# A change to a kernel

A Trainium2 kernel in Tile for eight cores. Each change is traced through the code before it is run; then its result is given, and at the end why.

## The inputs

From the reference program:

~~~python
kernel_name = 'mk_seq_preln_d1_jaxref_r8_8495e8'
~~~

The reference program's inputs, by name, type and shape, before any split over the cores:

~~~text
L0_attn_x: bfloat16 [4, 1024, 256]
L0_attn_z: bfloat16 [4, 256, 256]
L0_attn_W_bc: bfloat16 [128, 256]
L0_attn_W_dt: bfloat16 [256, 64]
L0_attn_b_dt: bfloat16 [256]
L0_attn_A_log: bfloat16 [256, 32]
L0_attn_D_param: bfloat16 [256]
L0_ffn_conv_w: bfloat16 [256, 2]
L0_ffn_Wq: bfloat16 [256, 128]
L0_ffn_Wk: bfloat16 [256, 128]
L0_ffn_Wv: bfloat16 [256, 256]
L0_ffn_Wg: bfloat16 [256, 256]
L0_ffn_router_w: bfloat16 [16, 16, 2]
L0_ffn_Wout: bfloat16 [256, 256]
~~~

## The kernel

This version passes the check below. Lines that stand in the diff are not repeated here, as marked.

~~~python
import math
from contextlib import ExitStack
import concourse.bass as bass
from concourse import mybir
F32 = mybir.dt.float32
BF = mybir.dt.bfloat16
HF = mybir.dt.float16
OP = mybir.AluOpType
ACT = mybir.ActivationFunctionType
AX = mybir.AxisListType
ENG = mybir.EngineType
GROUPS = [list(range(8))]
EPS = 1e-5
NG = 32
ZP = 128
def input_shard_spec():
    return {
        "L0_attn_x": (("core_a", "core_b"), None, None),
        "L0_attn_W_dt": ("hbm", None),
        "L0_attn_b_dt": ("hbm",),
        "L0_attn_A_log": ("hbm", None),
        "L0_attn_D_param": ("hbm",),
    }
def kernel(tc, ins, outs):
    nc = tc.nc
    V, S, G, T = nc.vector, nc.scalar, nc.gpsimd, nc.tensor
    out = outs[0]
    x = ins["L0_attn_x"]
    with ExitStack() as st:
        P = st.enter_context(tc.tile_pool(name="cst", bufs=1))
        PS = st.enter_context(tc.tile_pool(name="ps", bufs=1, space=bass.MemoryType.PSUM))
        early = st.enter_context(ExitStack())
        F = early.enter_context(tc.tile_pool(name="front", bufs=1))
        L = early.enter_context(tc.tile_pool(name="loop", bufs=3))
# ... lines 35 to 60 stand in the diff
        wdt = F.tile([128, 64], BF, name="wdt")
        alog = F.tile([32, 128], BF, name="alog")
        bdr = F.tile([128, 2, 128], BF, name="bdr")
        nc.sync.dma_start(out=wbc[:], in_=ins["L0_attn_W_bc"][:, :])
        nc.scalar.dma_start(out=wdt[:], in_=ins["L0_attn_W_dt"][:, :])
        for j in range(4):
            (nc.sync if j % 2 == 0 else nc.scalar).dma_start(
                out=xb[:, 2 * j : 2 * j + 2], in_=xr[:, 2 * j : 2 * j + 2]
            )
        nc.scalar.dma_start(
            out=bdr[:, 0], in_=ins["L0_attn_b_dt"][:].unsqueeze(0).broadcast_to([128, 128])
        )
        nc.sync.dma_start(
            out=alog[:], in_=ins["L0_attn_A_log"][:, :].flatten().rearrange("(g p) -> g p", p=128)
        )
# ... lines 76 to 85 stand in the diff
        G.memset(zer[:], 0.0)
        for t in (idb, idf):
            G.memset(t[:], 0.0)
            G.affine_select(
                out=t[:], in_=t[:], compare_op=OP.not_equal, fill=1.0, base=0,
# ... lines 91 to 96 stand in the diff
        G.memset(sel[:], 1.0)
        G.affine_select(
            out=sel[:], in_=sel[:], compare_op=OP.is_ge, fill=0.0, base=0,
            pattern=[[-32, 4]], channel_multiplier=1,
        )
        G.affine_select(
            out=sel[:], in_=sel[:], compare_op=OP.is_ge, fill=0.0, base=31,
            pattern=[[32, 4]], channel_multiplier=-1,
        )
        NW = 4
        ws_ = [F.tile([128, 1026], HF, name=f"w{i}") for i in range(NW)]
        for i in range(NW):
            G.memset(ws_[i][:, 0:1], 0.0)
        idr = F.tile([128, 32, 4, 32], HF, name="idr")
        def fill_idr(eng, i, n):
            o_ = idr[:, i : i + n].rearrange("p g d n -> p (g d) n")
            i_ = idh[:, 4 * i : 4 * i + 4 * n].unsqueeze(2).broadcast_to([128, 4 * n, 32])
            (eng.copy if eng is S else eng.tensor_copy)(out=o_, in_=i_)
        fill_idr(G, 0, 4)
        wsum = F.tile([128, 1], F32, name="wsum")
        V.tensor_reduce(out=wsum[:], in_=wbc[:], axis=AX.X, op=OP.add)
        V.tensor_scalar(out=wsum[:], in0=wsum[:], scalar1=1.0 / 256, scalar2=None, op0=OP.mult)
# ... lines 119 to 125 stand in the diff
        T.transpose(pw[0:64, 0:128], wdt[:], idb[:])
        wdtT = F.tile([64, 128], F32, name="wdtT")
        V.tensor_copy(out=wdtT[:], in_=pw[0:64, 0:128])
        for k in range(2):
            T.transpose(pc[:, 512 + 128 * k : 640 + 128 * k], wcf[:, 128 * k : 128 * k + 128], idf[:])
        for k in range(2):
            T.matmul(
                pc[:, 128 * k : 128 * k + 128], wcf[0:64, 128 * k : 128 * k + 128], wdtT[:],
                start=True, stop=True,
            )
        wall = F.tile([128, 2, 2, 192], HF, name="wall")
        ptv = pc[:, 512:768].rearrange("p (k n) -> p k n", k=2)[:, :, 64:128]
# ... lines 138 to 145 stand in the diff
                out=wrep[:, k],
                in_=wall[:, k // 2, k % 2, 128:192].rearrange("p (s n) -> p s n", s=2)
                .unsqueeze(2).broadcast_to([128, 2, 4, 32]),
            )
        pk = PS.tile([128, 2, 1024], BF, name="pk", tag="p0")
        xT = F.tile([128, 2, 1024], BF, name="xT")
        for c in range(8):
            for k in range(2):
                T.transpose(pk[:, k, 128 * c : 128 * c + 128], xb[:, c, 128 * k : 128 * k + 128], idb[:])
            if c % 2 == 1:
                S.copy(out=xT[:, :, 128 * (c - 1) : 128 * (c + 1)], in_=pk[:, :, 128 * (c - 1) : 128 * (c + 1)])
        T.transpose(pw[:, 1024:1056], alog[:], idb[0:32, 0:32])
# ... lines 158 to 174 stand in the diff
            n = 0
            for a in range(2):
                for k in range(2):
                    T.matmul(
                        o, xT[:, k, 128 * c : 128 * c + 128], wall[:, a, k], start=(n == 0), stop=(n == 3),
                        skip_group_check=True,
                    )
                    n += 1
        pB = pair(0, "pB")
        for r in range(2):
            for k in range(4):
                T.matmul(
                    pB[:, 512 * r : 512 * r + 512], wrep[:, k, 0].rearrange("p c n -> p (c n)"),
                    xT[:, k % 2, 512 * r : 512 * r + 512], start=(k == 0), stop=(k == 3),
                )
        def pdv(c, lo, hi):
            return pd[c // 4][:, (c // 2) % 2, 192 * (c % 2) + lo : 192 * (c % 2) + hi]
        zd = F.tile([128, 8, 128], F32, name="zd")
        d32 = F.tile([128, 8, 128], F32, name="d32")
        xcr = F.tile([128, 8, 128], F32, name="xcr")
        dth = F.tile([128, 8, 128], HF, name="dth")
        duh = F.tile([128, 8, 128], HF, name="duh")
        S.preload_act_table(ACT.Softplus)
        for h in range(2):
            for c in range(4 * h, 4 * h + 4):
                V.scalar_tensor_tensor(
                    out=zd[:, c], in0=pdv(c, 0, 128), scalar=rstd[:, c : c + 1], in1=bdr[:, 0],
                    op0=OP.mult, op1=OP.add,
# ... lines 203 to 210 stand in the diff
        bct = F.tile([128, 8, 64], F32, name="bct")
        tab = F.tile([128, 2, 1024], HF, name="tab")
        ptr_ = pair(1, "ptr", HF)
        dtT = F.tile([128, 1024], HF, name="dtT")
        duT = F.tile([128, 1024], HF, name="duT")
        for h in range(2):
            cs = slice(4 * h, 4 * h + 4)
            V.tensor_copy(out=dth[:, cs], in_=d32[:, cs])
            V.tensor_tensor(out=duh[:, cs], in0=d32[:, cs], in1=xcr[:, cs], op=OP.mult)
            for c in range(4 * h, 4 * h + 4):
                T.transpose(ptr_[:, 128 * c : 128 * c + 128], dth[:, c], idh[:])
            for c in range(4 * h, 4 * h + 4):
                T.transpose(ptr_[:, 1024 + 128 * c : 1152 + 128 * c], duh[:, c], idh[:])
            V.tensor_copy(out=dtT[:, 512 * h : 512 * h + 512], in_=ptr_[:, 512 * h : 512 * h + 512])
            V.tensor_copy(out=duT[:, 512 * h : 512 * h + 512], in_=ptr_[:, 1024 + 512 * h : 1536 + 512 * h])
        S.copy(out=tab[:, 0], in_=pB[:])
        for i in range(2):
            S.copy(
# ... lines 229 to 234 stand in the diff
            nc.sync.dma_start(
                out=dubs[g][:], in_=duT[4 * g : 4 * g + 4].unsqueeze(1).broadcast_to([4, 32, 1024])
            )
        npb = [0]
        def bcast(src, g, name):
            pb = pair((3, 2, 1)[npb[0] % 3], name)
            npb[0] += 1
            for r in range(2):
                T.matmul(
                    pb[:, 512 * r : 512 * r + 512], idr[:, g].rearrange("p d n -> p (d n)"),
                    src[:, 512 * r : 512 * r + 512], start=True, stop=True,
                )
            return pb
        def decay(g):
            pb = bcast(dtT, g, "pb")
            ats[g] = L.tile([128, 1024], HF, name="at")
            S.activation(ats[g][:], pb[:], ACT.Exp, scale=aneg[:, g : g + 1])
        def inject(g):
            G.tensor_tensor(out=ws_[g % NW][:, 1:1025], in0=tab[:, 0], in1=dubs[g][:], op=OP.mult)
        def scan(g):
            kt = L.tile([128, 1024], HF, name="kt")
            V.tensor_tensor_scan(
                out=kt[:], data0=ws_[g % NW][:, 0:1024], data1=ats[g][:], initial=0.0, op0=OP.add, op1=OP.mult
            )
            z = L.tile([128, 1024], HF, name="z")
            zs[g] = z
            zp = ZP if g < NG - 2 else 0
            V.tensor_tensor(out=z[:, zp:], in0=kt[:, zp:], in1=tab[:, 1, zp:], op=OP.mult)
            if zp:
                G.tensor_tensor(out=z[:, 0:zp], in0=kt[:, 0:zp], in1=tab[:, 1, 0:zp], op=OP.mult)
        load_du(1)
        load_du(2)
        fill_idr(G, 4, 4)
        decay(0)
        pdu = bcast(duT, 0, "pdu")
        V.tensor_tensor(out=ws_[0][:, 1:1025], in0=pdu[:], in1=tab[:, 0], op=OP.mult)
        pC = pair(0, "pC")
        for r in range(2):
            for k in range(4):
                T.matmul(
                    pC[:, 512 * r : 512 * r + 512], wrep[:, k, 1].rearrange("p c n -> p (c n)"),
                    xT[:, k % 2, 512 * r : 512 * r + 512], start=(k == 0), stop=(k == 3),
                )
        S.copy(out=tab[:, 1], in_=pC[:])
        inject(1)
        decay(1)
        yp = pair(0, "yp")
        for r in range(2):
            T.matmul(
                yp[:, 512 * r : 512 * r + 512], zer[:, 0:128], zer[:], start=True, stop=False, skip_group_check=True
# ... lines 285 to 318 stand in the diff
            if g + 2 < NG:
                decay(g + 2)
                inject(g + 2)
            scan(g)
            own(g)
            for c in range(8):
                ol = slice(128 * c + 4 * g, 128 * c + 4 * g + 4)
                T.matmul(
                    yp[:, ol], zs[g][:, 128 * c : 128 * c + 128], sel[:], start=False, stop=False,
                    skip_group_check=True,
                )
# ... lines 330 to 351 stand in the diff
            )
# ... lines 353 to 597 stand in the diff
~~~

## The check

Each version is built for the chip and then run in the instruction-level simulator with its race detector on. The run must end, and the outputs must be finite and agree with the reference within bounds. A version can fail by a data race, a semaphore race, a deadlock, NaN or inf, wrong values, a read of memory that it has not written, or a refusal by the build. The simulator fills memory that was never written with NaN and refuses most reads of bytes that still belong to an earlier tile. Tile gives a tile its slot at its first write; tiles of one tag take their slots in the order in which the code first writes them, while other ready work may be reordered; a deadlock over slots is found when the kernel is built.

## Change 1, to the kernel above

~~~diff
--- before.py
+++ after.py
@@ -35,26 +35,38 @@
         st.enter_context(tc.manual_schedule(engines={ENG.PE, ENG.Activation, ENG.DVE, ENG.Pool, ENG.SP}))
         def pair(i, name, dt=F32):
             return PS.tile([128, 1024 if dt == F32 else 2048], dt, name=name, tag=f"p{i}")
-        def rsqrt(out_, var_, n, name):
-            v = P.tile([128, n], F32, name=f"v_{name}")
-            y = P.tile([128, n], F32, name=f"y_{name}")
-            a = P.tile([128, n], F32, name=f"a_{name}")
+        def rsqrt_steps(pool, out_, var_, n, name):
+            v = pool.tile([128, n], F32, name=f"v_{name}")
+            y = pool.tile([128, n], F32, name=f"y_{name}")
+            a = pool.tile([128, n], F32, name=f"a_{name}")
             i32 = mybir.dt.int32
             V.tensor_scalar(out=v[:], in0=var_, scalar1=EPS, scalar2=None, op0=OP.add)
+            yield
             V.tensor_scalar(
                 out=a[:].bitcast(i32), in0=v[:].bitcast(i32), scalar1=1, scalar2=None,
                 op0=OP.logical_shift_right,
             )
+            yield
             V.tensor_scalar(
                 out=y[:].bitcast(i32), in0=a[:].bitcast(i32), scalar1=-1, scalar2=0x5F3759DF,
                 op0=OP.mult, op1=OP.add,
             )
+            yield
             for it in range(2):
                 V.tensor_tensor(out=a[:], in0=y[:], in1=y[:], op=OP.mult)
+                yield
                 V.scalar_tensor_tensor(out=a[:], in0=a[:], scalar=-0.5, in1=v[:], op0=OP.mult, op1=OP.mult)
+                yield
                 V.scalar_tensor_tensor(
                     out=out_ if it == 1 else y[:], in0=a[:], scalar=1.5, in1=y[:], op0=OP.add, op1=OP.mult
                 )
+                yield
+        def rsqrt(*args):
+            for _ in rsqrt_steps(*args):
+                pass
+        yrecv = P.tile([128, 8, 128], F32, name="yrecv")
+        PIECES = ((0, 2), (2, 3), (3, 4))
+        evs = [P.tile([128, 8, 256 * (b - a)], BF, name=f"ev{a}") for a, b in PIECES]
         xb = P.tile([128, 8, 256], BF, name="xb")
         xr = x[0].rearrange("(c p) d -> p c d", p=128)
         wbc = F.tile([128, 256], BF, name="wbc")
@@ -76,10 +88,6 @@
         nc.sync.dma_start(
             out=bdr[:, 1], in_=ins["L0_attn_D_param"][:].unsqueeze(0).broadcast_to([128, 128])
         )
-        def kload(name, key, n):
-            t = P.tile([128, 2, n], BF, name=name)
-            nc.sync.dma_start(out=t[:], in_=ins[key][:, :].rearrange("(k p) n -> p k n", p=128))
-            return t
         idb = F.tile([128, 128], BF, name="idb")
         idf = P.tile([128, 128], F32, name="idf")
         zer = F.tile([128, 512], HF, name="zer")
@@ -91,6 +99,9 @@
                 pattern=[[-1, 128]], channel_multiplier=1,
             )
         off = (V.partition_id() % 2) * 128
+        off_g = (G.partition_id() % 2) * 128
+        off_s = (S.partition_id() % 2) * 128
+        S.preload_act_table_set("natural_log_exp_and_others")
         idh = P.tile([128, 128], HF, name="idh")
         V.tensor_copy(out=idh[:], in_=idb[:])
         sel = P.tile([128, 4], HF, name="sel")
@@ -119,7 +130,7 @@
         wcf = F.tile([128, 256], F32, name="wcf")
         V.tensor_scalar(out=wcf[:], in0=wbc[:], scalar1=wsum[:], scalar2=None, op0=OP.subtract)
         warm = pair(3, "warm")
-        for i in range(10):
+        for i in range(5):
             T.matmul(warm[:, 0:512], zer[:, 0:128], zer[:], start=True, stop=True)
         pw = pair(1, "pw", BF)
         pc = pair(2, "pc")
@@ -138,8 +149,26 @@
         pcv = pc[:, 0:256].rearrange("p (k n) -> p k n", k=2)
         S.copy(out=wall[:, 0, :, 128:192], in_=ptv)
         S.copy(out=wall[:, 0, :, 0:128], in_=pcv)
+        st6 = F.tile([128, 8, 6], F32, name="st6")
+        mv = F.tile([128, 8, 2], F32, name="mv")
+        v8 = F.tile([128, 8], F32, name="v8")
+        lv = F.tile([128, 8], F32, name="lv")
+        rstd = P.tile([128, 8], F32, name="rstd")
+        r2 = F.tile([128, 8], F32, name="r2")
+        std = F.tile([128, 8], F32, name="std")
+        nmean = F.tile([128, 8], F32, name="nmean")
+        def stats(cs):
+            for c in cs:
+                V.bn_stats(out=st6[:, c], in_=xb[:, c])
+                if c:
+                    V.bn_aggr(out=mv[:, c - 1], in_=st6[:, c - 1])
+        stats((0, 1, 2, 3))
         V.tensor_tensor(out=wall[:, 1, :, 0:128], in0=pcv, in1=wall[:, 0, :, 0:128], op=OP.subtract)
         V.tensor_tensor(out=wall[:, 1, :, 128:192], in0=ptv, in1=wall[:, 0, :, 128:192], op=OP.subtract)
+        stats((4, 5, 6, 7))
+        V.bn_aggr(out=mv[:, 7], in_=st6[:, 7])
+        V.tensor_scalar(out=v8[:], in0=mv[:, :, 1], scalar1=EPS, scalar2=None, op0=OP.add)
+        V.tensor_scalar(out=nmean[:], in0=mv[:, :, 0], scalar1=-1.0, scalar2=None, op0=OP.mult)
         wrep = F.tile([128, 4, 2, 4, 32], HF, name="wrep")
         for k in range(4):
             G.tensor_copy(
@@ -158,17 +187,9 @@
         aneg = P.tile([128, 32], F32, name="aneg")
         S.activation(aneg[:], pw[:, 1024:1056], ACT.Exp)
         S.mul(out=aneg[:], in_=aneg[:], mul=-1.0)
-        st6 = F.tile([128, 8, 6], F32, name="st6")
-        mv = F.tile([128, 8, 2], F32, name="mv")
-        rstd = P.tile([128, 8], F32, name="rstd")
-        r2 = F.tile([128, 8], F32, name="r2")
-        nmean = F.tile([128, 8], F32, name="nmean")
-        for c in range(8):
-            V.bn_stats(out=st6[:, c], in_=xb[:, c])
-            V.bn_aggr(out=mv[:, c], in_=st6[:, c])
-        rsqrt(rstd[:], mv[:, :, 1], 8, "ln1")
-        V.tensor_tensor(out=r2[:], in0=rstd[:], in1=rstd[:], op=OP.mult)
-        V.tensor_scalar(out=nmean[:], in0=mv[:, :, 0], scalar1=-1.0, scalar2=None, op0=OP.mult)
+        S.activation(lv[:], v8[:], ACT.Ln)
+        S.activation(rstd[:], lv[:], ACT.Exp, scale=-0.5)
+        S.activation(r2[:], lv[:], ACT.Exp, scale=-1.0)
         pd = [PS.tile([128, 2, 512], F32, name=f"pd{i}", tag=f"p{2 + i}") for i in range(2)]
         for c in range(8):
             o = pd[c // 4][:, (c // 2) % 2, 192 * (c % 2) : 192 * (c % 2) + 192]
@@ -203,8 +224,8 @@
                 )
             S.activation(d32[:, 4 * h : 4 * h + 4], zd[:, 4 * h : 4 * h + 4], ACT.Softplus)
         for c in range(8):
-            V.tensor_scalar(
-                out=xcr[:, c], in0=xb[:, c, bass.ds(off, 128)], scalar1=nmean[:, c : c + 1],
+            G.tensor_scalar(
+                out=xcr[:, c], in0=xb[:, c, bass.ds(off_g, 128)], scalar1=nmean[:, c : c + 1],
                 scalar2=r2[:, c : c + 1], op0=OP.add, op1=OP.mult,
             )
         S.preload_act_table(ACT.Exp)
@@ -229,6 +250,9 @@
                 out=bct[:, 4 * i : 4 * i + 4].rearrange("p (b c) n -> p b c n", b=2),
                 in_=pd[i][:, :, 0:384].rearrange("p b (c n) -> p b c n", c=2)[:, :, :, 128:192],
             )
+        cc = st.enter_context(
+            tc.collective(replica_groups=GROUPS, shared_outs=[yrecv[:]] + [e[:] for e in evs], sems=4)
+        )
         dubs, ats, zs = {}, {}, {}
         def load_du(g):
             dubs[g] = L.tile([128, 1024], HF, name="dub", bufs=4)
@@ -285,34 +309,82 @@
             )
         xce = F.tile([128, 8, 128], F32, name="xce")
         due = F.tile([128, 8, 128], F32, name="due")
+        xst = F.tile([128, 8, 128], F32, name="xst")
         gbc = F.tile([128, 8, 32], F32, name="gbc")
         gt_ = F.tile([128, 8], F32, name="gt_")
         def own(step):
             if step == 0:
                 V.tensor_tensor(out=gbc[:], in0=bct[:, :, 0:32], in1=bct[:, :, 32:64], op=OP.mult)
                 V.tensor_reduce(out=gt_[:], in_=gbc[:], axis=AX.X, op=OP.add)
+                V.tensor_tensor(out=std[:], in0=v8[:], in1=rstd[:], op=OP.mult)
             elif 1 <= step < 5:
                 cs = slice(2 * step - 2, 2 * step)
                 G.tensor_tensor(out=due[:, cs], in0=d32[:, cs], in1=xcr[:, cs], op=OP.mult)
             elif 5 <= step < 9:
                 for c in (2 * step - 10, 2 * step - 9):
                     S.mul(out=due[:, c], in_=due[:, c], mul=gt_[:, c : c + 1])
-                    S.activation(
-                        xce[:, c], xb[:, c, bass.ds(off_s, 128)], ACT.Identity, bias=nmean[:, c : c + 1]
-                    )
+                    S.mul(out=xce[:, c], in_=xcr[:, c], mul=v8[:, c : c + 1])
             elif 9 <= step < 13:
                 cs = slice(2 * step - 18, 2 * step - 16)
                 G.tensor_tensor(
                     out=xce[:, cs], in0=xce[:, cs], in1=bdr[:, 1].unsqueeze(1).broadcast_to([128, 2, 128]),
                     op=OP.mult,
                 )
+                for c in (2 * step - 18, 2 * step - 17):
+                    S.mul(out=xst[:, c], in_=xb[:, c, bass.ds(off_s, 128)], mul=std[:, c : c + 1])
             elif 13 <= step < 21:
                 c = step - 13
                 sl = slice(128 * c, 128 * c + 128)
-                T.matmul(yp[:, sl], idf[:], due[:, c], start=False, stop=False, skip_group_check=True)
-                T.matmul(yp[:, sl], idf[:], xce[:, c], start=False, stop=False, skip_group_check=True)
-        off_s = (S.partition_id() % 2) * 128
-        wk = wv = None
+                for t in (due, xce, xst):
+                    T.matmul(yp[:, sl], idf[:], t[:, c], start=False, stop=False, skip_group_check=True)
+        wk = P.tile([128, 2, 128], BF, name="wk")
+        wv = P.tile([128, 2, 256], BF, name="wv")
+        wq = P.tile([128, 2, 128], BF, name="wq")
+        wg = P.tile([128, 2, 256], BF, name="wg")
+        wo = P.tile([128, 2, 256], BF, name="wo")
+        rw = P.tile([128, 256, 2], BF, name="rw")
+        cwb = P.tile([128, 2, 2], BF, name="cwb")
+        cwf = P.tile([128, 2, 2], F32, name="cwf")
+        wgp = P.tile([128, 2, 16, 16], BF, name="wgp")
+        wkr = P.tile([128, 4, 2, 128], HF, name="wkr")
+        wkl = P.tile([128, 4, 2, 128], HF, name="wkl")
+        rc = P.tile([128, 3, 64, 4], F32, name="rc")
+        rs = P.tile([128, 3, 64, 4], F32, name="rs")
+        xr_ = P.tile([128, 3, 32, 2, 4], F32, name="xr_")
+        mask = P.tile([128, 4, 4, 16], F32, name="mask")
+        def wload(t, key):
+            nc.sync.dma_start(out=t[:], in_=ins[key][:, :].rearrange("(k p) n -> p k n", p=128))
+        def load_ffn_a():
+            wload(wk, "L0_ffn_Wk")
+            wload(wv, "L0_ffn_Wv")
+            nc.sync.dma_start(
+                out=rw[:].rearrange("p d r -> p (d r)"),
+                in_=ins["L0_ffn_router_w"][:, :, :].flatten().unsqueeze(0).broadcast_to([128, 512]),
+            )
+            nc.sync.dma_start(out=cwb[:], in_=ins["L0_ffn_conv_w"][:, :].rearrange("(k p) r -> p k r", p=128))
+        def load_ffn_b():
+            wload(wq, "L0_ffn_Wq")
+            wload(wg, "L0_ffn_Wg")
+            wop = ins["L0_ffn_Wout"][:, :].rearrange("(h e) n -> e h n", e=16)
+            for k in range(2):
+                nc.sync.dma_start(out=wo[:, k], in_=wop[8 * k : 8 * k + 8])
+        def prep_steps():
+            S.copy(out=cwf[:], in_=cwb[:])
+            yield
+            S.copy(out=wkr[:, 0], in_=wk[:])
+            yield
+            for k in range(2):
+                S.copy(out=wgp[:, k], in_=wg[:, k].rearrange("p (h e) -> p e h", e=16))
+                yield
+            wk3 = wk[:].rearrange("p k (h i) -> p (k h) i", i=4)
+            for dl in range(3):
+                for i in range(4):
+                    ang = (dl + 1) / 10000.0 ** (i / 4.0)
+                    S.mul(out=rc[:, dl, :, i], in_=wk3[:, :, i], mul=math.cos(ang))
+                    yield
+                    S.mul(out=rs[:, dl, :, i], in_=wk3[:, :, i], mul=math.sin(ang))
+                    yield
+        prep = prep_steps()
         for g in range(NG):
             if g + 3 < NG:
                 load_du(g + 3)
@@ -330,22 +402,12 @@
             if 1 <= g and 8 + 4 * (g - 1) < 32:
                 fill_idr(S, 8 + 4 * (g - 1), 4)
             if g == 2:
-                wk = kload("wk", "L0_ffn_Wk", 128)
-                wv = kload("wv", "L0_ffn_Wv", 256)
-                rw = P.tile([128, 256, 2], BF, name="rw")
-                nc.sync.dma_start(
-                    out=rw[:].rearrange("p d r -> p (d r)"),
-                    in_=ins["L0_ffn_router_w"][:, :, :].flatten().unsqueeze(0).broadcast_to([128, 512]),
-                )
+                load_ffn_a()
             if g == 4:
-                wq = kload("wq", "L0_ffn_Wq", 128)
-                wg = kload("wg", "L0_ffn_Wg", 256)
-                wo = kload("wo", "L0_ffn_Wout", 256)
-                cw = P.tile([128, 256, 2], BF, name="cw")
-                nc.sync.dma_start(
-                    out=cw[:].rearrange("p d r -> p (d r)"),
-                    in_=ins["L0_ffn_conv_w"][:, :].flatten().unsqueeze(0).broadcast_to([128, 512]),
-                )
+                load_ffn_b()
+            if g >= 12:
+                for _ in range(2):
+                    next(prep, None)
         for r in range(2):
             T.matmul(
                 yp[:, 512 * r : 512 * r + 512], zer[:, 0:128], zer[:], start=False, stop=True, skip_group_check=True
@@ -353,245 +415,312 @@
         S.preload_act_table(ACT.Silu)
         ysend = P.tile([128, 8, 128], F32, name="ysend")
         for c in range(8):
-            V.scalar_tensor_tensor(
-                out=ysend[:, c], in0=yp[:, 128 * c : 128 * c + 128], scalar=rstd[:, c : c + 1],
-                in1=xb[:, c, bass.ds(off, 128)], op0=OP.mult, op1=OP.add,
-            )
+            o_, i_ = ysend[:, c], yp[:, 128 * c : 128 * c + 128]
+            if c % 2 == 0:
+                V.tensor_scalar(out=o_, in0=i_, scalar1=rstd[:, c : c + 1], scalar2=None, op0=OP.mult)
+            else:
+                S.mul(out=o_, in_=i_, mul=rstd[:, c : c + 1])
+        inc = cc.remote_dma_broadcast_einops(
+            yrecv[:], ysend[:], remote_sem=cc.sems[0], rearrange="R P S F -> S P R F"
+        )
+        cc.wait_inc(cc.sems[0], inc, acquire=[yrecv[:]])
+        x1 = yrecv[:].rearrange("p (l f) d -> p l (f d)", l=4)
         early.close()
         Q = st.enter_context(tc.tile_pool(name="tail", bufs=1, reuse_waits="tile"))
-        yrecv = Q.tile([128, 8, 128], F32, name="yrecv")
-        evs = [Q.tile([128, 8, 512], BF, name=f"ev{i}") for i in range(2)]
-        cc = st.enter_context(
-            tc.collective(replica_groups=GROUPS, shared_outs=[yrecv[:], evs[0][:], evs[1][:]], sems=3)
-        )
-        inc = cc.remote_dma_broadcast_einops(
-            yrecv[:], ysend[:], remote_sem=cc.sems[0], rearrange="R P S F -> S P R F"
-        )
-        cc.wait_inc(cc.sems[0], inc, acquire=[yrecv[:]])
-        x1 = yrecv[:].rearrange("p (l f) d -> p l (f d)", l=4)
-        rot = P.tile([128, 3, 2, 4], F32, name="rot")
+        BK = [pair(i, f"bk{i}") for i in range(4)]
+        def bank(i):
+            return BK[i // 2][:, 512 * (i % 2) : 512 * (i % 2) + 512]
+        for _ in range(34):
+            T.matmul(bank(4), idh[:], wv[:].rearrange("p k n -> p (k n)"), start=True, stop=True)
+        for _ in prep:
+            pass
         for dl in range(3):
-            for i in range(4):
-                ang = (dl + 1) / 10000.0 ** (i / 4.0)
-                G.memset(rot[:, dl, 0, i : i + 1], math.cos(ang))
-                G.memset(rot[:, dl, 1, i : i + 1], math.sin(ang))
-        BK = [pair(i, f"bk{i}") for i in range(4)]
-        def bank(i, name):
-            return BK[i // 2][:, 512 * (i % 2) : 512 * (i % 2) + 512]
-        wkr = Q.tile([128, 4, 2, 128], HF, name="wkr")
-        wkl = Q.tile([128, 4, 2, 128], HF, name="wkl")
-        G.tensor_copy(out=wkr[:, 0], in_=wk[:])
-        for dl in range(3):
-            xc = Q.tile([128, 32, 2, 4], F32, name=f"xc{dl}", tag="xc")
-            xs_ = Q.tile([128, 32, 2, 4], F32, name=f"xs{dl}", tag="xs")
-            cb = rot[:, dl, 0].unsqueeze(1).broadcast_to([128, 64, 4])
-            sb = rot[:, dl, 1].unsqueeze(1).broadcast_to([128, 64, 4])
-            wk3 = wk[:].rearrange("p k (h i) -> p (k h) i", i=4)
-            G.tensor_tensor(out=xc[:].rearrange("p h r i -> p (h r) i"), in0=wk3, in1=cb, op=OP.mult)
-            G.tensor_tensor(out=xs_[:].rearrange("p h r i -> p (h r) i"), in0=wk3, in1=sb, op=OP.mult)
-            xr_ = Q.tile([128, 32, 2, 4], F32, name=f"xr{dl}", tag="xr")
-            G.tensor_tensor(out=xr_[:, :, 0], in0=xc[:, :, 0], in1=xs_[:, :, 1], op=OP.add)
-            G.tensor_tensor(out=xr_[:, :, 1], in0=xc[:, :, 1], in1=xs_[:, :, 0], op=OP.subtract)
-            xf = xr_[:].rearrange("p h r i -> p (h r i)")
+            c4 = rc[:, dl].rearrange("p (h r) i -> p h r i", r=2)
+            s4 = rs[:, dl].rearrange("p (h r) i -> p h r i", r=2)
+            G.tensor_tensor(out=xr_[:, dl, :, 0], in0=c4[:, :, 0], in1=s4[:, :, 1], op=OP.add)
+            G.tensor_tensor(out=xr_[:, dl, :, 1], in0=c4[:, :, 1], in1=s4[:, :, 0], op=OP.subtract)
+            xf = xr_[:, dl].rearrange("p h r i -> p (h r i)")
             hf = wkr[:, dl + 1].rearrange("p k n -> p (k n)")
-            G.tensor_copy(out=hf, in_=xf)
+            S.copy(out=hf, in_=xf)
             G.tensor_tensor(out=wkl[:, dl + 1].rearrange("p k n -> p (k n)"), in0=xf, in1=hf, op=OP.subtract)
+        G.memset(mask[:], 0.0)
+        for l in range(4):
+            G.memset(mask[:, l, 0 : l + 1], 1.0)
         rd = Q.tile([128, 256], F32, name="rd")
         V.tensor_tensor(out=rd[:], in0=rw[:, :, 0], in1=rw[:, :, 1], op=OP.subtract)
         wvr = Q.tile([128, 2, 256], F32, name="wvr")
         V.tensor_tensor(out=wvr[:], in0=wv[:], in1=rd[:].unsqueeze(1).broadcast_to([128, 2, 256]), op=OP.mult)
         wdf = Q.tile([128, 2, 16], F32, name="wdf")
+        wvm = Q.tile([128, 32], F32, name="wvm")
+        wv3 = wv[:].rearrange("p k (h e) -> p (k h) e", e=16)
+        V.tensor_reduce(out=wvm[:], in_=wv3, axis=AX.X, op=OP.add)
         V.tensor_reduce(
             out=wdf[:].rearrange("p k h -> p (k h)"),
             in_=wvr[:].rearrange("p k (h e) -> p (k h) e", e=16), axis=AX.X, op=OP.add,
         )
+        V.tensor_scalar(out=wvm[:], in0=wvm[:], scalar1=1.0 / 16, scalar2=None, op0=OP.mult)
         wd = Q.tile([128, 2, 16], HF, name="wd")
         V.tensor_copy(out=wd[:], in_=wdf[:])
-        wvm = Q.tile([128, 32], F32, name="wvm")
-        wv3 = wv[:].rearrange("p k (h e) -> p (k h) e", e=16)
-        V.tensor_reduce(out=wvm[:], in_=wv3, axis=AX.X, op=OP.add)
-        V.tensor_scalar(out=wvm[:], in0=wvm[:], scalar1=1.0 / 16, scalar2=None, op0=OP.mult)
-        wvc = Q.tile([128, 2, 256], HF, name="wvc")
-        V.tensor_tensor(
-            out=wvc[:].rearrange("p k (h e) -> p (k h) e", e=16), in0=wv3,
-            in1=wvm[:].unsqueeze(2).broadcast_to([128, 32, 16]), op=OP.subtract,
-        )
-        cw0 = Q.tile([128, 256], BF, name="cw0")
-        cw1 = Q.tile([128, 256], BF, name="cw1")
-        G.tensor_copy(out=cw0[:], in_=cw[:, :, 0])
-        G.tensor_copy(out=cw1[:], in_=cw[:, :, 1])
+        wvc = Q.tile([128, 2, 16, 16], HF, name="wvc")
+        for k in range(2):
+            V.tensor_tensor(
+                out=wvc[:, k].rearrange("p e h -> p h e"), in0=wv3[:, 16 * k : 16 * k + 16],
+                in1=wvm[:, 16 * k : 16 * k + 16].unsqueeze(2).broadcast_to([128, 16, 16]), op=OP.subtract,
+            )
         s26 = Q.tile([128, 4, 6], F32, name="s26")
         mv2 = Q.tile([128, 4, 2], F32, name="mv2")
         rs2 = Q.tile([128, 4], F32, name="rs2")
+        nb2 = Q.tile([128, 4], F32, name="nb2")
         for l in range(4):
             V.bn_stats(out=s26[:, l], in_=x1[:, l])
-            V.bn_aggr(out=mv2[:, l], in_=s26[:, l])
-        rsqrt(rs2[:], mv2[:, :, 1], 4, "ln2")
+            if l:
+                V.bn_aggr(out=mv2[:, l - 1], in_=s26[:, l - 1])
+        V.bn_aggr(out=mv2[:, 3], in_=s26[:, 3])
+        rsqrt(Q, rs2[:], mv2[:, :, 1], 4, "ln2")
+        V.scalar_tensor_tensor(
+            out=nb2[:], in0=mv2[:, :, 0], scalar=-1.0, in1=rs2[:], op0=OP.mult, op1=OP.mult
+        )
         xn = Q.tile([128, 4, 256], F32, name="xn")
         for l in range(4):
-            V.tensor_scalar(
-                out=xn[:, l], in0=x1[:, l], scalar1=mv2[:, l, 0:1], scalar2=rs2[:, l : l + 1],
-                op0=OP.subtract, op1=OP.mult,
-            )
-        m0 = Q.tile([128, 3, 256], F32, name="m0")
-        xc_ = Q.tile([128, 4, 256], F32, name="xcv")
-        V.tensor_tensor(out=xc_[:], in0=xn[:], in1=cw1[:].unsqueeze(1).broadcast_to([128, 4, 256]), op=OP.mult)
-        G.tensor_tensor(out=m0[:], in0=xn[:, 0:3], in1=cw0[:].unsqueeze(1).broadcast_to([128, 3, 256]), op=OP.mult)
-        V.tensor_tensor(out=xc_[:, 1:4], in0=xc_[:, 1:4], in1=m0[:], op=OP.add)
-        xs = Q.tile([128, 4, 256], F32, name="xsl")
-        S.activation(xs[:].rearrange("p l d -> p (l d)"), xc_[:].rearrange("p l d -> p (l d)"), ACT.Silu)
-        ptr = [bank(0, "ptr0"), bank(1, "ptr1")]
-        xsT = Q.tile([128, 2, 2, 4, 128], HF, name="xsT")
+            if l in (1, 3):
+                S.activation(
+                    xn[:, l], x1[:, l], ACT.Identity, bias=nb2[:, l : l + 1], scale=rs2[:, l : l + 1]
+                )
+            else:
+                V.tensor_scalar(
+                    out=xn[:, l], in0=x1[:, l], scalar1=mv2[:, l, 0:1], scalar2=rs2[:, l : l + 1],
+                    op0=OP.subtract, op1=OP.mult,
+                )
+        m0 = Q.tile([128, 2, 384], F32, name="m0")
+        xcv = Q.tile([128, 2, 384], F32, name="xcv")
+        xs = Q.tile([128, 2, 512], F32, name="xs")
+        xsT = Q.tile([128, 2, 2, 512], HF, name="xsT")
+        for l in range(4):
+            for k in range(2):
+                T.transpose(
+                    bank(k)[:, 128 * l : 128 * l + 128], xn[:, l, 128 * k : 128 * k + 128], idf[:]
+                )
         for k in range(2):
-            for l in range(4):
-                T.transpose(ptr[k][:, 128 * l : 128 * l + 128], xs[:, l, 128 * k : 128 * k + 128], idf[:])
-            S.copy(out=xsT[:, 0, k].rearrange("p l t -> p (l t)"), in_=ptr[k][:])
-            V.tensor_tensor(
-                out=xsT[:, 1, k].rearrange("p l t -> p (l t)"), in0=ptr[k][:],
-                in1=xsT[:, 0, k].rearrange("p l t -> p (l t)"), op=OP.subtract,
-            )
-        pq = bank(4, "pq")
-        pkk = [bank(5, "pk0f"), bank(6, "pk1f"), bank(7, "pk2f")]
-        pv = [bank(2, "pv0"), bank(3, "pv1")]
-        pg = [bank(1, "pg0"), bank(0, "pg1")]
+            S.mul(out=m0[:, k], in_=bank(k)[:, 0:384], mul=cwf[:, k, 0:1])
+            V.scalar_tensor_tensor(
+                out=xcv[:, k], in0=bank(k)[:, 128:512], scalar=cwf[:, k, 1:2], in1=m0[:, k],
+                op0=OP.mult, op1=OP.add,
+            )
+        for k in range(2):
+            S.activation(xs[:, k, 0:128], bank(k)[:, 0:128], ACT.Silu, scale=cwf[:, k, 1:2])
+            S.activation(xs[:, k, 128:512], xcv[:, k], ACT.Silu)
+            V.tensor_copy(out=xsT[:, 0, k], in_=xs[:, k])
+            V.tensor_tensor(out=xsT[:, 1, k], in0=xs[:, k], in1=xsT[:, 0, k], op=OP.subtract)
         def proj(o, l, *terms):
             n, last = 0, 2 * len(terms) - 1
             for a, w_ in terms:
                 for k in range(2):
-                    T.matmul(o, xsT[:, a, k, l], w_[:, k], start=(n == 0), stop=(n == last), skip_group_check=True)
+                    T.matmul(
+                        o, xsT[:, a, k, 128 * l : 128 * l + 128], w_(k), start=(n == 0), stop=(n == last),
+                        skip_group_check=True,
+                    )
                     n += 1
-        pdl = pkk[1][:, 384:448]
+        pdl = bank(3)[:, 0:64]
         for l in range(4):
-            proj(pdl[:, 16 * l : 16 * l + 16], l, (0, wd))
+            proj(pdl[:, 16 * l : 16 * l + 16], l, (0, lambda k: wd[:, k]))
         for l in range(4):
-            proj(pq[:, 128 * l : 128 * l + 128], l, (0, wq), (1, wq))
-        kslot = {0: pkk[0][:, 0:512], 1: pkk[1][:, 0:384], 2: pkk[2][:, 0:256], 3: pkk[2][:, 256:384]}
-        for m in range(4):
-            for dl in range(4 - m):
-                terms = [(0, wkr[:, dl]), (1, wkr[:, dl])]
+            proj(
+                bank(2)[:, 128 * l : 128 * l + 128], l, (0, lambda k: wq[:, k]), (1, lambda k: wq[:, k])
+            )
+        for l in range(2):
+            for m in range(l + 1):
+                dl = l - m
+                terms = [(0, lambda k: wkr[:, dl, k]), (1, lambda k: wkr[:, dl, k])]
                 if dl:
-                    terms.append((0, wkl[:, dl]))
-                proj(kslot[m][:, 128 * dl : 128 * dl + 128], m, *terms)
+                    terms.append((0, lambda k: wkl[:, dl, k]))
+                proj(bank(4 + l)[:, 128 * m : 128 * m + 128], m, *terms)
         for l in range(4):
-            proj(pv[l // 2][:, 256 * (l % 2) : 256 * (l % 2) + 256], l, (0, wvc))
-        for l in range(4):
-            proj(pg[l // 2][:, 256 * (l % 2) : 256 * (l % 2) + 256], l, (0, wg))
+            proj(
+                bank(l // 2)[:, 256 * (l % 2) : 256 * (l % 2) + 256], l,
+                (0, lambda k: wvc[:, k].rearrange("p e h -> p (e h)")),
+            )
+        for l in range(2, 4):
+            for m in range(l + 1):
+                dl = l - m
+                terms = [(0, lambda k: wkr[:, dl, k]), (1, lambda k: wkr[:, dl, k])]
+                if dl:
+                    terms.append((0, lambda k: wkl[:, dl, k]))
+                proj(bank(4 + l)[:, 128 * m : 128 * m + 128], m, *terms)
         q = Q.tile([128, 4, 128], F32, name="q")
-        S.activation(q[:].rearrange("p l d -> p (l d)"), pq[:], ACT.Silu)
         th = Q.tile([128, 64], F32, name="th")
+        vv = Q.tile([128, 4, 256], HF, name="vv")
+        sg = Q.tile([128, 4, 256], HF, name="sg")
         S.activation(th[:], pdl, ACT.Abs)
         S.activation(th[:], th[:], ACT.Tanh, scale=0.5)
-        vv = Q.tile([128, 4, 256], HF, name="vv")
+        S.activation(q[:].rearrange("p l d -> p (l d)"), bank(2), ACT.Silu)
         for i in range(2):
-            S.copy(out=vv[:, 2 * i : 2 * i + 2].rearrange("p l d -> p (l d)"), in_=pv[i][:])
-        sg = Q.tile([128, 4, 256], HF, name="sg")
-        for i in range(2):
-            S.activation(sg[:, 2 * i : 2 * i + 2].rearrange("p l d -> p (l d)"), pg[i][:], ACT.Silu)
+            S.copy(out=vv[:, 2 * i : 2 * i + 2].rearrange("p l d -> p (l d)"), in_=bank(i))
         rt = Q.tile([128, 4, 16], F32, name="rt")
+        eq = Q.tile([128, 4, 4, 16], F32, name="eq")
+        cnt = Q.tile([128, 4, 16], F32, name="cnt")
+        inv = Q.tile([128, 4, 16], F32, name="inv")
+        ws = Q.tile([128, 4, 16], F32, name="ws")
+        ew = Q.tile([128, 4, 4, 16], F32, name="ew")
         V.tensor_scalar(out=rt[:].rearrange("p l h -> p (l h)"), in0=pdl, scalar1=0.0, scalar2=None, op0=OP.is_ge)
-        eq = Q.tile([128, 10, 16], F32, name="eq")
-        base = {0: 0, 1: 4, 2: 7, 3: 9}
-        for m in range(4):
-            n = 4 - m
-            V.tensor_tensor(
-                out=eq[:, base[m] : base[m] + n], in0=rt[:, m:4],
-                in1=rt[:, m : m + 1].broadcast_to([128, n, 16]), op=OP.is_equal,
-            )
-        cnt = Q.tile([128, 4, 16], F32, name="cnt")
-        G.tensor_copy(out=cnt[:], in_=eq[:, 0:4])
-        G.tensor_tensor(out=cnt[:, 1:4], in0=cnt[:, 1:4], in1=eq[:, 4:7], op=OP.add)
-        G.tensor_tensor(out=cnt[:, 2:4], in0=cnt[:, 2:4], in1=eq[:, 7:9], op=OP.add)
-        G.tensor_tensor(out=cnt[:, 3:4], in0=cnt[:, 3:4], in1=eq[:, 9:10], op=OP.add)
-        inv = Q.tile([128, 4, 16], F32, name="inv")
+        V.tensor_tensor(
+            out=eq[:], in0=rt[:].unsqueeze(1).broadcast_to([128, 4, 4, 16]),
+            in1=rt[:].unsqueeze(2).broadcast_to([128, 4, 4, 16]), op=OP.is_equal,
+        )
+        G.tensor_tensor(out=eq[:], in0=eq[:], in1=mask[:], op=OP.mult)
+        G.tensor_tensor(out=cnt[:], in0=eq[:, :, 0], in1=eq[:, :, 1], op=OP.add)
+        G.tensor_tensor(out=inv[:], in0=eq[:, :, 2], in1=eq[:, :, 3], op=OP.add)
+        G.tensor_tensor(out=cnt[:], in0=cnt[:], in1=inv[:], op=OP.add)
         V.reciprocal(out=inv[:], in_=cnt[:])
-        ws = Q.tile([128, 4, 16], F32, name="ws")
         V.scalar_tensor_tensor(
             out=ws[:], in0=th[:].rearrange("p (l h) -> p l h", l=4), scalar=1.0, in1=inv[:], op0=OP.add, op1=OP.mult
         )
-        ew = Q.tile([128, 10, 16], F32, name="ew")
-        for m in range(4):
-            n = 4 - m
-            G.tensor_tensor(
-                out=ew[:, base[m] : base[m] + n], in0=eq[:, base[m] : base[m] + n], in1=ws[:, m:4], op=OP.mult
-            )
-        prod = Q.tile([128, 10, 128], F32, name="prod")
-        qk = Q.tile([128, 10, 16], F32, name="qk")
-        wgt = Q.tile([128, 10, 16], HF, name="wgt")
-        po = [bank(4, "po0"), bank(5, "po1")]
-        wvt = Q.tile([128, 10, 256], HF, name="wvt")
-        for m in range(4):
-            n = 4 - m
-            b0 = base[m]
+        G.tensor_tensor(
+            out=ew[:], in0=eq[:], in1=ws[:].unsqueeze(2).broadcast_to([128, 4, 4, 16]), op=OP.mult
+        )
+        prod = Q.tile([128, 4, 4, 128], F32, name="prod")
+        qk = Q.tile([128, 4, 4, 16], F32, name="qk")
+        wgt = Q.tile([128, 4, 4, 16], HF, name="wgt")
+        wvt = Q.tile([128, 10, 16, 16], HF, name="wvt")
+        sq = Q.tile([128, 4, 256], F32, name="sq")
+        var = Q.tile([128, 4, 16], F32, name="var")
+        rso = Q.tile([128, 4, 16], HF, name="rso")
+        grs = Q.tile([128, 4, 16, 16], HF, name="grs")
+        gt = Q.tile([128, 4, 256], HF, name="gt")
+        gT = Q.tile([128, 4, 2, 128], HF, name="gT")
+        fin = Q.tile([128, 1024], BF, name="fin")
+        def po(l, n=1):
+            return BK[0][:, 256 * l : 256 * (l + n)]
+        def scores(l):
+            n = l + 1
             V.tensor_tensor(
-                out=prod[:, b0 : b0 + n].rearrange("p a d -> p (a d)"), in0=kslot[m],
-                in1=q[:, m:4].rearrange("p a d -> p (a d)"), op=OP.mult,
+                out=prod[:, l, 0:n], in0=bank(4 + l)[:, 0 : 128 * n].rearrange("p (m d) -> p m d", d=128),
+                in1=q[:, l : l + 1].broadcast_to([128, n, 128]), op=OP.mult,
             )
             V.tensor_reduce(
-                out=qk[:, b0 : b0 + n].rearrange("p a h -> p (a h)"),
-                in_=prod[:, b0 : b0 + n].rearrange("p a (h e) -> p (a h) e", e=8), axis=AX.X, op=OP.add,
-            )
+                out=qk[:, l, 0:n].rearrange("p m h -> p (m h)"),
+                in_=prod[:, l, 0:n].rearrange("p m (h e) -> p (m h) e", e=8), axis=AX.X, op=OP.add,
+            )
+        def mix(l):
+            n = l + 1
+            b0 = l * (l + 1) // 2
             V.scalar_tensor_tensor(
-                out=wgt[:, b0 : b0 + n], in0=qk[:, b0 : b0 + n], scalar=0.5 * 8.0 ** -0.5,
-                in1=ew[:, b0 : b0 + n], op0=OP.mult, op1=OP.mult,
-            )
-            eng = G if m == 0 else V
-            for dl in range(n):
-                eng.tensor_tensor(
-                    out=wvt[:, b0 + dl].rearrange("p (h e) -> p h e", e=16),
-                    in0=vv[:, m].rearrange("p (h e) -> p h e", e=16),
-                    in1=wgt[:, b0 + dl].unsqueeze(2).broadcast_to([128, 16, 16]), op=OP.mult,
-                )
+                out=wgt[:, l, 0:n], in0=qk[:, l, 0:n], scalar=0.5 * 8.0 ** -0.5, in1=ew[:, l, 0:n],
+                op0=OP.mult, op1=OP.mult,
+            )
+            V.tensor_tensor(
+                out=wvt[:, b0 : b0 + n],
+                in0=vv[:, 0:n].rearrange("p m (e h) -> p m e h", h=16),
+                in1=wgt[:, l, 0:n].unsqueeze(2).broadcast_to([128, n, 16, 16]), op=OP.mult,
+            )
+            for m in range(n):
+                T.matmul(
+                    po(l), idh[:], wvt[:, b0 + m].rearrange("p e h -> p (e h)"), start=(m == 0), stop=(m == l),
+                    skip_group_check=True,
+                )
+            S.activation(sq[:, l], po(l), ACT.Square, scale=0.25)
+        def variance(l):
+            V.tensor_reduce(
+                out=var[:, l], in_=sq[:, l].rearrange("p (e h) -> p h e", h=16), axis=AX.X, op=OP.add
+            )
+        def norm_steps(i):
+            return rsqrt_steps(
+                Q, rso[:, 2 * i : 2 * i + 2].rearrange("p l h -> p (l h)"),
+                var[:, 2 * i : 2 * i + 2].rearrange("p l h -> p (l h)"), 32, f"ln3{i}",
+            )
+        def gate(l0, n):
+            V.tensor_tensor(
+                out=grs[:, l0 : l0 + n], in0=sg[:, l0 : l0 + n].rearrange("p l (e h) -> p l e h", h=16),
+                in1=rso[:, l0 : l0 + n].unsqueeze(2).broadcast_to([128, n, 16, 16]), op=OP.mult,
+            )
+            V.tensor_tensor(
+                out=gt[:, l0 : l0 + n].rearrange("p l d -> p (l d)"), in0=po(l0, n),
+                in1=grs[:, l0 : l0 + n].rearrange("p l e h -> p (l e h)"), op=OP.mult,
+            )
+        def send(i):
+            a, b = PIECES[i]
+            inc = cc.remote_dma_broadcast_einops(
+                evs[i][:], fin[:, 256 * a : 256 * b], remote_sem=cc.sems[1 + i], repeat="R p f -> S p R f"
+            )
+            cc.wait_inc(cc.sems[1 + i], inc, acquire=[evs[i][:]])
+            for l in range(a, b):
+                (nc.sync if l % 2 == 0 else nc.scalar).dma_start(
+                    out=out[l].rearrange("(c p) d -> p c d", p=128),
+                    in_=evs[i][:, :, 256 * (l - a) : 256 * (l - a) + 256],
+                )
+        scores(0)
+        scores(1)
         for l in range(4):
-            o = po[l // 2][:, 256 * (l % 2) : 256 * (l % 2) + 256]
-            for m in range(l, -1, -1):
-                T.matmul(o, idh[:], wvt[:, base[m] + l - m], start=(m == l), stop=(m == 0), skip_group_check=True)
-        sq = Q.tile([128, 4, 256], F32, name="sq")
-        var = Q.tile([128, 64], F32, name="var")
-        rso = Q.tile([128, 64], F32, name="rso")
-        on = Q.tile([128, 4, 256], F32, name="on")
-        gt = Q.tile([128, 4, 256], HF, name="gt")
-        for i in range(2):
-            S.activation(sq[:, 2 * i : 2 * i + 2].rearrange("p l d -> p (l d)"), po[i][:], ACT.Square, scale=0.25)
-            V.tensor_reduce(
-                out=var[:, 32 * i : 32 * i + 32],
-                in_=sq[:, 2 * i : 2 * i + 2].rearrange("p l (h e) -> p (l h) e", e=16), axis=AX.X, op=OP.add,
-            )
-        rsqrt(rso[:], var[:], 64, "ln3")
-        for i in range(2):
+            proj(
+                BK[1][:, 256 * l : 256 * l + 256], l, (0, lambda k: wgp[:, k].rearrange("p e h -> p (e h)"))
+            )
+        S.activation(sg[:, 0:2].rearrange("p l d -> p (l d)"), bank(2), ACT.Silu)
+        S.activation(sg[:, 2:4].rearrange("p l d -> p (l d)"), bank(3), ACT.Silu)
+        mix(0)
+        mix(1)
+        scores(2)
+        variance(0)
+        variance(1)
+        steps = norm_steps(0)
+        next(steps)
+        next(steps)
+        mix(2)
+        for _ in range(2):
+            next(steps)
+        n = 4
+        V.tensor_tensor(
+            out=prod[:, 3], in0=bank(7).rearrange("p (m d) -> p m d", d=128),
+            in1=q[:, 3:4].broadcast_to([128, n, 128]), op=OP.mult,
+        )
+        next(steps)
+        V.tensor_reduce(
+            out=qk[:, 3].rearrange("p m h -> p (m h)"),
+            in_=prod[:, 3].rearrange("p m (h e) -> p (m h) e", e=8), axis=AX.X, op=OP.add,
+        )
+        next(steps)
+        next(steps)
+        mix(3)
+        for _ in steps:
+            pass
+        gate(0, 2)
+        pgt = pair(2, "pgt", HF)
+        pf = pair(3, "pf")
+        def finish(l0, n, eng):
+            for l in range(l0, l0 + n):
+                for k in range(2):
+                    c0 = 256 * l + 128 * k
+                    T.transpose(pgt[:, c0 : c0 + 128], gt[:, l, 128 * k : 128 * k + 128], idh[:])
+            o_ = gT[:, l0 : l0 + n].rearrange("p l k t -> p (l k t)")
+            i_ = pgt[:, 256 * l0 : 256 * (l0 + n)]
+            if eng is S:
+                S.copy(out=o_, in_=i_)
+            else:
+                V.tensor_copy(out=o_, in_=i_)
+            for l in range(l0, l0 + n):
+                for k in range(2):
+                    T.matmul(
+                        pf[:, 256 * l : 256 * l + 256], gT[:, l, k], wo[:, k], start=(k == 0), stop=(k == 1),
+                        skip_group_check=True,
+                    )
+        def add(l0, n):
             V.tensor_tensor(
-                out=on[:, 2 * i : 2 * i + 2].rearrange("p l (h e) -> p (l h) e", e=16),
-                in0=po[i][:].rearrange("p (h e) -> p h e", e=16),
-                in1=rso[:, 32 * i : 32 * i + 32].unsqueeze(2).broadcast_to([128, 32, 16]), op=OP.mult,
-            )
-            V.tensor_tensor(
-                out=gt[:, 2 * i : 2 * i + 2], in0=on[:, 2 * i : 2 * i + 2], in1=sg[:, 2 * i : 2 * i + 2], op=OP.mult
-            )
-        pgt = pair(3, "pgt", HF)
-        gT = Q.tile([128, 4, 2, 128], HF, name="gT")
-        for l in range(4):
-            for k in range(2):
-                c0 = 256 * l + 128 * k
-                T.transpose(pgt[:, c0 : c0 + 128], gt[:, l, 128 * k : 128 * k + 128], idh[:])
-        V.tensor_copy(out=gT[:, 0:2].rearrange("p l k t -> p (l k t)"), in_=pgt[:, 0:512])
-        S.copy(out=gT[:, 2:4].rearrange("p l k t -> p (l k t)"), in_=pgt[:, 512:1024])
-        pf = [bank(0, "pf0"), bank(1, "pf1")]
-        fin = Q.tile([128, 1024], BF, name="fin")
-        for l in range(4):
-            o = pf[l // 2][:, 256 * (l % 2) : 256 * (l % 2) + 256]
-            for k in range(2):
-                T.matmul(o, gT[:, l, k], wo[:, k], start=(k == 0), stop=(k == 1), skip_group_check=True)
-        for i in range(2):
-            V.tensor_tensor(
-                out=fin[:, 512 * i : 512 * i + 512], in0=pf[i][:],
-                in1=x1[:, 2 * i : 2 * i + 2].rearrange("p l d -> p (l d)"), op=OP.add,
-            )
-        for i in range(2):
-            inc = cc.remote_dma_broadcast_einops(
-                evs[i][:], fin[:, 512 * i : 512 * i + 512], remote_sem=cc.sems[1 + i], repeat="R p f -> S p R f"
-            )
-            cc.wait_inc(cc.sems[1 + i], inc, acquire=[evs[i][:]])
-            for l in range(2):
-                (nc.sync if l == 0 else nc.scalar).dma_start(
-                    out=out[2 * i + l].rearrange("(c p) d -> p c d", p=128),
-                    in_=evs[i][:, :, 256 * l : 256 * l + 256],
-                )
+                out=fin[:, 256 * l0 : 256 * (l0 + n)], in0=pf[:, 256 * l0 : 256 * (l0 + n)],
+                in1=x1[:, l0 : l0 + n].rearrange("p l d -> p (l d)"), op=OP.add,
+            )
+        finish(0, 2, S)
+        variance(2)
+        variance(3)
+        steps = norm_steps(1)
+        for _ in range(6):
+            next(steps)
+        add(0, 2)
+        send(0)
+        for _ in steps:
+            pass
+        gate(2, 1)
+        finish(2, 1, S)
+        gate(3, 1)
+        finish(3, 1, V)
+        add(2, 1)
+        send(1)
+        add(3, 1)
+        send(2)
~~~

### Trace

1. Hunks in order:
- rsqrt becomes a generator with a pool argument; yrecv and three evs (8192, 4096, 4096 bytes) move to P.
- kload is dropped; off_g and off_s are taken early; the natural-log/exp set is preloaded; warm matmuls go from 10 to 5.
- LN1 statistics move between the wall writes; rstd and r2 come from Ln and Exp on ScalarE.
- xcr moves to GpSimd.
- The collective opens before the loop, with four semaphores.
- own gains std and xst; wkr, wkl and xr_ move to P tiles; prep runs inside the loop.
- ysend is only yp*rstd, split over VectorE and ScalarE.
- The tail is rewritten: conv on transposed data, (e h) layouts, three sends.

2. Statistics. `stats((0, 1, 2, 3))` writes st6[0..3] and mv[0..2]. The second call aggregates mv[3] at c=4 and mv[6] at c=7, and `V.bn_aggr(out=mv[:, 7]` closes the set. v8 and nmean then read all eight. `S.activation(lv[:], v8[:], ACT.Ln)` has a positive input because EPS is added. Exp(-0.5 lv) is the inverse deviation and Exp(-lv) is r2. Every byte is written before it is read.

3. Is the residual lost, since ysend no longer adds xb? std = v8*rstd is the deviation, xst = xb*std enters yp through idf, and ysend multiplies by rstd; deviation times rstd is 1. xce = xcr*v8 = (x+nmean)*r2*v8 = x-mean, the earlier quantity. The residual is carried.

4. own by trips. Step 1 writes due[0:2], step 4 due[6:8]. Step 5 scales c=0,1; step 8 scales 6,7. Step 9 multiplies xce[0:2] and writes xst[0], xst[1]; step 12 writes 6,7. Step 13 multiplies t[:,0] for all three and step 20 does c=7. Each chunk precedes its matmul. off_s is now defined before use. The GpSimd operands of xcr (xb, nmean, r2, xcr) are all SBUF, so its lack of a PSUM port does not matter.

5. Prep. It yields 1+1+2+24 = 28 times; g=12..31 gives 40 calls with a default, so it finishes at g=25. The loads come at g=2 and g=4, before g=12. `for _ in prep: pass` is then empty. rc and rs at dl, i cover all 64 groups; xr_[..,0] = c0+s1 and xr_[..,1] = c1-s0, as removed. `wop[8 * k : 8 * k + 8]` is [8,16,256] into [128,256], 32768 elements each; the retained load_du pairs [128,1024] with [4,32,1024] in the same way. Row p is e-8k times 16 plus h, matching gt's (e h) columns.

6. Collective and lifetime. Can a peer write yrecv while an earlier tile owns the bytes? yrecv and evs are separate P tiles with bufs=1 and no earlier user, unlike the old Q placement over F and L. sems[0] serves ysend and 1, 2, 3 serve the pieces (0,2), (2,3), (3,4). One broadcast uses each semaphore, so no wait can be met by another piece's increments. Output slices at l=0,1 are 0 and 256; l=2 and l=3 use offset 0. Does opening it before `early.close()` upset the pools? No printed line ties the collective to the F or L storage.

7. ysend on two engines. c=0 is read from yp by VectorE and c=1 by ScalarE, in one PSUM bank. The Trainium skill's PSUM page says that even two reads on the same bank and quadrant collide. Both accesses go through one Tile tensor, yp, and Tile orders different engines within a bank, so this closes.

8. Tail banks. The 34 warm matmuls fill bank 4, whose columns 0:128 the K projection later overwrites with start. Banks 0 and 1 take eight transposes; m0 reads columns 0:384 (layers 0..2) and xcv reads 128:512 with cwf[:,k,1], so layer l gets cw1*x[l]+cw0*x[l-1]. Layer 0 is Silu with scale cwf[:,k,1:2]. cwf's partition is the channel in half k, matching the transposed layout. VectorE takes one PSUM tensor input each time.

9. Reuse. pdl lies in bank 3 and q in bank 2; Abs, is_ge and Silu read them before the wgp projection overwrites BK[1]. The wvc projection goes to banks 0 and 1 after the xs reads, and vv copies precede po writes. Bank 4+l holds l+1 keys, at most 512 columns.
Accumulation: could a start erase another group's partial sum? Each group's matmuls are adjacent on TensorE before the next group starts in that bank, and clearing bits leaves finished data, by the PSUM page. po(0) is complete before po(1) starts, and pf likewise.

10. Tags p2 and p3. pgt and pf replace BK[2] and BK[3]. The last reads there are scores(1) on bank 5 and the prod of bank 7, both issued before the first transpose of finish. BK[0] and BK[1] stay as they are. No later use of bank 4..7 appears, so the slot wait has no cycle.

11. Scores. eq[l][m] compares rt[m] with rt[l]; mask keeps m<=l; cnt sums four m and is at least 1 from the diagonal. ew multiplies by ws[l]. mix uses b0 = 0, 1, 3, 6, with l=3 ending at 10, inside wvt. wgt[l,m,h] broadcasts over e against vv's (e h). The widest operands have three free dimensions.

12. Generator counts. rsqrt_steps has 3+6 = 9 yields. norm_steps(0) takes 2, 2, 1, 2 = 7, then the remainder before gate(0,2). norm_steps(1) takes 6, then the remainder before gate(2,1). rso is complete at each gate. var sums squares scaled by 0.25, a mean over 16.

13. Does the scalar queue's output DMA in send(0) block? It may hold ScalarE until all peers send piece 0, but that send depends only on add(0,2) and earlier work, so no circular wait forms. send(1) follows add(2,1), whose pf columns finish(2,1,S) filled; add(3,1) reads columns from finish(3,1,V).

14. Space: P adds about 30 KiB, with front and loop near 90 KiB together, well below 208 KiB.

15. Forecast: no fault follows from the printed lines. The riskiest new access is the peers' writing of evs and yrecv under the early collective; it closes because these are sole-use P tiles, with one semaphore per piece and an acquire on each wait. Remaining doubt lies in builder calls with unseen rules.

Verdict before the run: it passes the check (chance of passing: 80 in 100).

### Result

The version passed the check.

## Why change 1 passed

A near version read memory that it had not written, or went out of bounds:

~~~text
concourse.bass_interp.WorkerFailure: Worker process crashed during simulation: 1 (exit code 1), 2 (exit code 1), 3 (exit code 1), 4 (exit code 1), 5 (exit code 1), 6 (exit code 1), 7 (exit code 1), 8 (exit code 1)
Worker 1 raised RuntimeError: Attempt to read data for sbuf tensor wkr_396 (id: 67) accessed memory that's partially uninitialized
(The other workers' errors are in this exception's `raised`, and on stderr.)
~~~

From that version to this one:

~~~diff
--- before.py
+++ after.py
@@ -432,5 +432,5 @@
             return BK[i // 2][:, 512 * (i % 2) : 512 * (i % 2) + 512]
         for _ in range(34):
-            T.matmul(bank(4), idh[:], wkr[:, :, 0], start=True, stop=True)
+            T.matmul(bank(4), idh[:], wv[:].rearrange("p k n -> p (k n)"), start=True, stop=True)
         for _ in prep:
             pass
~~~

The place that could most easily have broken is the block of 34 warming matmuls in the tail: `T.matmul(bank(4), idh[:], wv[:].rearrange("p k n -> p (k n)"), start=True, stop=True)`. The rule, from the check's statement and the near version's message, is that every byte a plain matmul reads must have been written first.

The near version took `wkr[:, :, 0]` as the moving operand. That view spans all four leading slots of wkr. At that point only slot 0 is written, by `S.copy(out=wkr[:, 0], in_=wk[:])` in prep. Slots 1 to 3 are written by `S.copy(out=hf, in_=xf)`, with `hf = wkr[:, dl + 1]...`, which stands after the matmuls. So three quarters of the operand, 384 of 512 columns, was unwritten, and the message names wkr as "partially uninitialized".

The passing line reads wv, whose whole [128, 2, 256] tile is loaded by `wload(wv, "L0_ffn_Wv")` in load_ffn_a at g == 2, long before the tail. The shape stays 512 columns, one bank, and idh is written near the start. The result in bank(4) is discarded, because the K projection for l = 0 writes columns 0:128 with its own start flag and nothing reads the other columns.

On a chip. No chip run of this version is shown, and a pass in the simulator leaves that open.

The trace in hindsight. The forecast was right, but the deciding place was passed over. Step 8 says only "The 34 warm matmuls fill bank 4" and checks the output, without asking who wrote wv; step 5 supplies "The loads come at g=2 and g=4" without linking it to them.

Step 13 holds: it says of the output DMA that "It may hold ScalarE until all peers send piece 0". `cc.wait_inc` executes nothing and holds no engine by default; the later read of evs is what waits for the count. That DMA's wait may sit on the queue that issues it, which for l = 1 is ScalarE's, and the circular wait was rightly denied.

Step 14's "near 90 KiB together" holds: the tiles in the printed lines and the diff come to about 67 KiB a partition for front and 26 KiB for loop. The pass settles the builder doubt in step 15.

To carry over. When matmuls are added only to keep TensorE busy, check that every column of their operands is written by an earlier line, even though the product is thrown away.
